# Moving the per-tile degree and surplus counts from VectorE to ScalarE accumulator outputs in the neighbour-max phase

A Trainium2 kernel in raw Bass, reviewed for correctness before it was run.

## The reference

~~~python
import numpy as np
import jax
import jax.numpy as jnp
def _softmax(x, axis=-1):
    return jax.nn.softmax(x, axis=axis)
def _gelu(x):
    return jax.nn.gelu(x, approximate=True)
def _silu(x):
    return jax.nn.silu(x)
def _sigmoid(x):
    return jax.nn.sigmoid(x)
def _layernorm(x, axis=-1, eps=1e-5):
    m = jnp.mean(x, axis=axis, keepdims=True)
    v = jnp.var(x, axis=axis, keepdims=True)
    return (x - m) / jnp.sqrt(v + eps)
def _scatter_add(tgt, idx, src, axis=0):
    return tgt.at[idx].add(src)
def _segment_sum(src, seg, n):
    return jax.ops.segment_sum(src, seg, n)
kernel_name = 'mk_adj_resnorm_d4_adj_128_d11013'
def setup_inputs(seed: int = 0):
    np.random.seed(seed)
    _w = jnp.asarray
    def _rec_inputs():
        import jax
        import jax.numpy as jnp
        _gk = jax.random.key(seed)
        x = -0.000929 + 1 * jax.random.normal(jax.random.fold_in(_gk, 1), (8192, 128), jnp.float32)
        _a = jax.random.bernoulli(jax.random.fold_in(_gk, 2), 0.00195312, (8192, 8192))
        _a = jnp.logical_or(_a, jnp.swapaxes(_a, -1, -2))
        _a = jnp.logical_or(_a, jnp.eye(8192, dtype=bool))
        adj = _a.astype(jnp.int32)
        return x, adj
    x, adj = _rec_inputs()
    def _L0_gnn_setup():
        import jax
        import jax.numpy as jnp
        import numpy as np
        from jax import lax
        N = 8192
        F = 128
        CHUNK = 64
        key = jax.random.key(seed)
        kx, ka = jax.random.split(key)
        X = jax.random.normal(kx, (N, F), dtype=jnp.float32)
        adj = jax.random.randint(ka, (N, N), 0, 2, dtype=jnp.int32)
        return {'X': X, 'adj': adj}
    _L0_gnn_all = _L0_gnn_setup()
    _L0_gnn_in = {k: v for k, v in _L0_gnn_all.items() if k in ()}
    del _L0_gnn_all
    def _L1_gnn_setup():
        import jax, jax.numpy as jnp
        import numpy as np
        N = 8192
        IN = 128
        OUT = 128
        THR = 0.0001
        ALPHA = 0.2
        NEG = -1000000000.0
        key = jax.random.key(seed)
        k1, k2, k3, k4 = jax.random.split(key, 4)
        inp = jax.random.normal(k1, (N, IN), jnp.float32)
        W = jax.random.normal(k2, (IN, OUT), jnp.float32) * (1.414 * np.sqrt(2.0 / (IN + OUT)))
        a = jax.random.normal(k3, (2 * OUT, 1), jnp.float32) * (1.414 * np.sqrt(2.0 / (2 * OUT + 1)))
        adj = jax.random.randint(k4, (N, N), 0, 2, jnp.int32)
        return {'input': inp, 'W': W, 'a': a, 'adj': adj, 'M': N}
    _L1_gnn_all = _L1_gnn_setup()
    _L1_gnn_in = {k: v for k, v in _L1_gnn_all.items() if k in ('W', 'a', )}
    del _L1_gnn_all
    def _L2_gnn_setup():
        import jax, jax.numpy as jnp
        import numpy as np
        N = 8192
        IN_F = 128
        OUT_F = 128
        ALPHA = 0.2
        NEG_FILL = -9000000000000000.0
        key = jax.random.key(seed)
        k_adj, k_h, k_w, k_a = jax.random.split(key, 4)
        adj = jax.random.randint(k_adj, (N, N), 0, 2, dtype=jnp.int32)
        h = jax.random.normal(k_h, (N, IN_F), dtype=jnp.float32)
        W = jax.random.normal(k_w, (IN_F, OUT_F), dtype=jnp.float32) * (2.0 / (IN_F + OUT_F)) ** 0.5
        a = jax.random.normal(k_a, (2 * OUT_F, 1), dtype=jnp.float32) * (2.0 / (2 * OUT_F + 1)) ** 0.5
        return {'adj': adj, 'h': h, 'W': W, 'a': a}
    _L2_gnn_all = _L2_gnn_setup()
    _L2_gnn_in = {k: v for k, v in _L2_gnn_all.items() if k in ('W', 'a', )}
    del _L2_gnn_all
    def _L3_gnn_setup():
        import jax, jax.numpy as jnp
        import numpy as np
        NEG_INF = -1000000000.0
        key = jax.random.key(seed)
        k1, k2, k3, k4 = jax.random.split(key, 4)
        N, Fin, Fout = (8192, 128, 128)
        h = jax.random.normal(k1, (N, Fin), dtype=jnp.float32)
        adj = jax.random.randint(k2, (N, N), 0, 2, dtype=jnp.int32)
        W = jax.random.normal(k3, (Fin, Fout), dtype=jnp.float32) * (1.0 / np.sqrt(Fin))
        a = jax.random.normal(k4, (2 * Fout,), dtype=jnp.float32) * (1.0 / np.sqrt(2 * Fout))
        return {'h': h, 'adj': adj, 'W': W, 'a': a}
    _L3_gnn_all = _L3_gnn_setup()
    _L3_gnn_in = {k: v for k, v in _L3_gnn_all.items() if k in ('W', 'a', )}
    del _L3_gnn_all
    return {
        "x": x,
        "adj": adj,
        "L1_gnn_W": _L1_gnn_in["W"],
        "L1_gnn_a": _L1_gnn_in["a"],
        "L2_gnn_W": _L2_gnn_in["W"],
        "L2_gnn_a": _L2_gnn_in["a"],
        "L3_gnn_W": _L3_gnn_in["W"],
        "L3_gnn_a": _L3_gnn_in["a"],
    }
def reference(x, adj, L1_gnn_W, L1_gnn_a, L2_gnn_W, L2_gnn_a, L3_gnn_W, L3_gnn_a):
    import jax
    import jax.numpy as jnp
    def _L0_gnn_ref(X, adj):
        import jax
        import jax.numpy as jnp
        import numpy as np
        from jax import lax
        N = 8192
        F = 128
        CHUNK = 64
        neg = jnp.finfo(X.dtype).min
        mask = adj != 0
        n, f = X.shape
        def body(_, mrows):
            vals = jnp.max(jnp.where(mrows[:, :, None], X[None, :, :], neg), axis=1)
            has_nbr = jnp.any(mrows, axis=1)
            return (None, jnp.where(has_nbr[:, None], vals, jnp.zeros((), X.dtype)))
        _, out = lax.scan(body, None, mask.reshape(n // CHUNK, CHUNK, n))
        return out.reshape(n, f)
    def _L1_gnn_ref(input, W, a, adj, M):
        import jax, jax.numpy as jnp
        import numpy as np
        N = 8192
        IN = 128
        OUT = 128
        THR = 0.0001
        ALPHA = 0.2
        NEG = -1000000000.0
        h = input @ W
        a_src = a[:OUT, 0]
        a_dst = a[OUT:, 0]
        e = jax.nn.leaky_relu((h[:M] @ a_src)[:, None] + (h @ a_dst)[None, :], negative_slope=ALPHA)
        valid = (adj[:M] > 0) & (h.sum(axis=1) != 0)[None, :]
        att = jax.nn.softmax(jnp.where(valid, e, NEG), axis=1)
        att = jnp.where(valid, att, 0.0)
        L = valid.sum(axis=1).astype(h.dtype)
        top = att.max(axis=1)
        attention = jnp.where(att >= THR, att, 0.0) * L[:, None]
        attention = jnp.where((top > THR)[:, None], attention, 0.0)
        h_prime = attention @ h
        return jax.nn.elu(h[:M] + h_prime)
    def _L2_gnn_ref(adj, h, W, a):
        import jax, jax.numpy as jnp
        import numpy as np
        N = 8192
        IN_F = 128
        OUT_F = 128
        ALPHA = 0.2
        NEG_FILL = -9000000000000000.0
        Wh = h @ W
        Wh1 = Wh @ a[:OUT_F, :]
        Wh2 = Wh @ a[OUT_F:, :]
        e = jax.nn.leaky_relu(Wh1 + Wh2.T, ALPHA)
        attention = jnp.where(adj > 0, e, jnp.float32(NEG_FILL))
        attention = jax.nn.softmax(attention, axis=1)
        h_prime = attention @ Wh
        return jax.nn.elu(h_prime)
    def _L3_gnn_ref(h, adj, W, a):
        import jax, jax.numpy as jnp
        import numpy as np
        NEG_INF = -1000000000.0
        Fout = W.shape[1]
        Wh = h @ W
        a1, a2 = (a[:Fout], a[Fout:])
        s_key = Wh @ a1
        s_qry = Wh @ a2
        e = jax.nn.leaky_relu(s_qry[:, None] + s_key[None, :], negative_slope=0.2)
        scores = jnp.where(adj > 0, e, jnp.float32(NEG_INF))
        attention = jax.nn.softmax(scores, axis=1)
        h_prime = attention @ Wh
        return jax.nn.elu(h_prime)
    x = _layernorm(x + _L0_gnn_ref(x, adj), axis=-1)
    x = _layernorm(x + _L1_gnn_ref(x, L1_gnn_W, L1_gnn_a, adj, 8192), axis=-1)
    x = _layernorm(x + _L2_gnn_ref(adj, x, L2_gnn_W, L2_gnn_a), axis=-1)
    x = _layernorm(x + _L3_gnn_ref(x, adj, L3_gnn_W, L3_gnn_a), axis=-1)
    return x
_drawn_inputs = setup_inputs
def setup_inputs(seed=0):
    import zlib
    import numpy as np
    out = dict(_drawn_inputs(seed))
    spreads = {}
    factors = {}
    for name, (base, spread) in spreads.items():
        noise = np.random.default_rng([zlib.crc32(name.encode()), seed]).standard_normal(out[name].shape)
        drawn = base * np.exp(spread * noise) if base else spread * noise
        out[name] = jnp.asarray(drawn.astype(out[name].dtype))
    for name, factor in factors.items():
        out[name] = (out[name] * factor).astype(out[name].dtype)
    return out
~~~

## The kernel before

This version passed the check below.

Parts that the change does not touch are left out, as marked.

~~~python
from contextlib import ExitStack
import concourse.bass as bass
from concourse import mybir
F32 = mybir.dt.float32
BF16 = mybir.dt.bfloat16
FP8 = mybir.dt.float8e4
I32 = mybir.dt.int32
U32 = mybir.dt.uint32
U8 = mybir.dt.uint8
U16 = mybir.dt.uint16
ALU = mybir.AluOpType
ACT = mybir.ActivationFunctionType
AXX = mybir.AxisListType.X
P = 128
N = 8192
F = 128
T = N // P
WORD = 16
WPG = P // WORD
COLS = 2 * WPG
NW = N // WORD
EXPONENT = 0x7F800000
TOP_BIT = 2.0 ** WORD
MORE = 8
DEEP = 4
SLOTS = 24
SIZES = (12, 3, 2, 2, 5)
GROUPS = len(SIZES)
FIRST = [sum(SIZES[:g]) for g in range(GROUPS)]
SURE = 2
HALF = SLOTS // 2
LATER = 2
SRT = (SLOTS + 7) // 8 * 8
CI = 512
NC = N // CI
TC = CI // P
STORE_AT = (0, 1, 3, 5)
STORES = TC * len(STORE_AT)
TRB = 8
PIECES = 4
PW = N // PIECES
HT = PW // P // TRB
COUNT_AT = {2: (0, 1), 3: (2,), 4: (3,), 5: (4,), 6: (5,), 7: (6, 7)}
BIG = 3.0e38
LOWEST_AT = 8
XQ = 4
SPLIT_BEHIND = {1: (0,), 2: (1, 2), 3: (3,)}
EPS = 1e-5
THR = 1e-4
TINY = 1e-30
QJ = T // 4
SPREAD_AT = 51
THETA_AT = 56
RATIO_AT = 8
CHAIN = 2
LN_EXP = "natural_log_exp_and_others"
STEPS_SET = "sigmoid_and_others"
WR = 8
BATCH = 8
AR = BATCH + 2
AHEAD_AT = 1
LAG = BATCH + 2
STEEP = 2.0 ** 30
EXPO_AT = 50
XW_AT = 36
NORM = 8
BEHIND = 4
WARM = 4
WARM_UP = 20
GXP = 8
WEIGHED_FIRST = 3
OWN_FIRST = tuple(range(1, T, 2))
OWN_AT = {12: 8, 24: 24, 34: 40, 46: 56}
OWN = tuple(OWN_AT.values())
# ... lines 75 to 78 left out
SPARE = []
SEMS = []
# ... lines 81 to 90 left out
class Phase:
# ... lines 92 to 96 left out
    def take(self, name):
        self.all.append(self.nc.alloc_semaphore(name=name))
# ... lines 99 to 148 left out
def neighbour_max(nc, x, adj, mask_t, x_ext, nm, deg, consts, constants):
    ident_b, ident, powers, code_no, firsts, row_no, sel, found, due, stats = consts
    nohas = found
    with ExitStack() as ctx:
        sb = lambda n, s, d: ctx.enter_context(nc.sbuf_tensor(n, s, d))
        sem = SEMS[0]
        adjb = sb("adjb", [P, PIECES, PW], I32)
        stage = sb("stage", [P, 2, T, CI], FP8)
        lone = sb("lone", [P, 2, 2, CI], FP8)
        top = sb("top", [P, 2, CI], F32)
        merged = sb("merged", [P, CI], F32)
        ring = sb("ring", [P, SLOTS, F], F32)
        xs = sb("xs", [P, 3, T, F], BF16)
        codes = sb("codes", [P, NW], F32)
        opens = sb("opens", [P, T, WPG], F32)
        top_bit = sb("top_bit", [P, 1], F32)
        keys = sb("keys", [P, NW + (DEEP - 1) * MORE], F32)
        many = sb("many", [P, MORE], F32)
        many_no = sb("many_no", [P, MORE], I32)
        many_high = sb("many_high", [P, DEEP - 1, MORE], F32)
        srt = sb("srt", [P, SRT], F32)
        bit = stats[:, 0:SRT, 1].bitcast(I32)
        base = sb("base", [P, SRT], I32)
        pad = sb("pad", [P, SRT], F32)
        junk = stats[:, :, 0]
        idx = sb("idx", [P, 2, SRT], U32)
        need = sb("need", [P, 2, 4], BF16)
        need_i = sb("need_i", [1, 2, 4], I32)
        missed = sb("missed", [P, 1], F32)
        missed_all = sb("missed_all", [P, 1], F32)
        flag = sb("flag", [P, 1], I32)
        ones = sb("ones", [P, 1], BF16)
        tp = [ctx.enter_context(nc.psum_tensor(f"tp{i}", [P, TRB, P], BF16)) for i in range(2)]
        tally = ctx.enter_context(nc.psum_tensor("tally", [P, T, COLS], F32))
        first_ps = ctx.enter_context(nc.psum_tensor("first_ps", [P, 2, CI], F32))
        sums = ctx.enter_context(nc.psum_tensor("sums", [P, 2, CI], F32))
        cnt, code_ps, before = tally[:, :, COLS - 1], tally[:, :, 0:WPG], tally[:, :, WPG:COLS - 1]
        spare_sums = tally[:, :, :].rearrange("p t c -> p (t c)")[:, 0:2 * CI].rearrange("p (a n) -> p a n", a=2)
        sums_of = lambda n, lasts: spare_sums if lasts and n > TC * 2 and n % 2 else sums[:, :, :]
        turned_ps = tp[1][:, :, :].rearrange("p a b -> p (a b)").bitcast(F32)
        need_ps = tp[1][0:1, 0, 0:8].bitcast(F32)
        high = keys[:, 0:NW]
        low_half = adjb[:, :, :].bitcast(BF16).rearrange("p h (n two) -> p h n two", two=2)[:, :, :, 0]
        constants_on_pool, constants_on_vector, again = constants(merged)
        x_in = [sem(f"x_in{k}") for k in range(XQ)]
        sel_made = sem("sel_made")
        x_copied = sem("x_copied")
        x_back = sem("x_back")
        rows_step = sem("rows_step")
        x_added = sem("x_added")
        split = sem("split")
        low_ready = sem("low_ready")
        low_in = sem("low_in")
        adj_in = [sem(f"adj_in{h}") for h in range(PIECES)]
        transposed = sem("transposed")
        evacuated = sem("evacuated")
        stage_out = [sem("stage_out0"), sem("stage_out1")]
        counted = sem("counted")
        opens_made = sem("opens_made")
        opens_free = sem("opens_free")
        cnt_used = sem("cnt_used")
        first_made = sem("first_made")
        lone_made = sem("lone_made")
        need_made = sem("need_made")
        need_summed = sem("need_summed")
        need_in = sem("need_in")
        sums_ready = sem("sums_ready")
        sums_used = sem("sums_used")
        top_turned = sem("top_turned")
        top_merged = sem("top_merged")
        top_used = sem("top_used")
        dve_step = sem("dve_step")
        side_step = sem("side_step")
        ring_step = sem("ring_step")
        idx_ready = sem("idx_ready")
        upper_free = sem("upper_free")
        lower_free = sem("lower_free")
        rest_free = sem("rest_free")
        gathered = sem("gathered")
# ... lines 228 to 239 left out
        FJ = 32
# ... lines 241 to 247 left out
        def _(sp):
            for h in range(PIECES):
                sp.dma_start(adjb[:, h, :], adj[0:P, h * PW:(h + 1) * PW]).then_inc(adj_in[h], 16)
            def rows(t):
                for h in range(PIECES):
                    hold(sp, transposed, (t - 1) * 8 + (h + 1) * HT)
                    sp.dma_start(adjb[:, h, :], adj[bass.ds(t * P, P), h * PW:(h + 1) * PW]).then_inc(adj_in[h], 16)
            for t in range(1, TC):
                for k in SPLIT_BEHIND[t]:
# ... lines 257 to 265 left out
            with sp.If(more != 0):
                with sp.Fori(0, T) as t:
                    hold(sp, fb_adj_used, t + 1)
                    sp.dma_start(fb_rows, adj[bass.ds(t * P, P), :]).then_inc(fb_adj, 16)
                    with sp.Fori(0, N // FJ) as s:
                        hold(sp, fb_step, (t * (N // FJ) + s) * 3 + 1)
# ... lines 272 to 275 left out
        def _(pool):
# ... lines 277 to 295 left out
            def gather(k, first, number, done):
                for s in range(first, first + number):
                    pool.indirect_dma_start(ring[:, s, :], None, x_ext,
                                            bass.IndirectOffsetOnAxis(ap=idx[:, k, s:s + 1], axis=0)).then_inc(done, 16)
            def report():
                extra.wait(0)
# ... lines 302 to 334 left out
            report()
            pool.wait_ge(x_back, 16)
            for quad in range(NC - 1):
                at = slice(quad * TC, (quad + 1) * TC)
                pool.wait_ge(rows_step, quad + 1)
                nc.gpsimd.tensor_tensor(out=nm[:, at, :], in0=nm[:, at, :], in1=x_again[:, at, :], op=ALU.add).then_inc(x_added, 1)
            pool.wait_ge(missed_ready, 1)
            nc.gpsimd.partition_all_reduce(missed_all[:, :], missed[:, :], P, bass.bass_isa.ReduceOp.max).then_inc(missed_shared, 1)
        @block.scalar
        def _(act):
            act.sem_inc(evacuated, 2)
            act.wait_ge(opens_free, 1)
            def lone_pair(p, b):
                hold(act, first_made, p + 1)
                nc.scalar.activation(lone[:, b, :, :], first_ps[:, :, :], ACT.Relu, saturate=False).then_inc(lone_made, 1)
            def phase(t, q, k, turn=True, needs=True, pairs=None, quad=None):
                if 1 <= t <= T:
                    act.wait_ge(counted, t)
                    nc.scalar.activation(opens[:, :, 1:WPG], before, ACT.Relu, bias=top_bit[:, 0:1], scale=-TOP_BIT).then_inc(opens_made, 1)
                for e in range(8):
                    if turn:
                        if k == 0 and e == 0:
                            if quad > 0:
                                act.wait_ge(stage_out[q], quad * STORES * 16)
                        hold(act, transposed, t * 8 + e + 1)
                        nc.scalar.activation(stage[:, q, e * TRB:(e + 1) * TRB, k * P:(k + 1) * P],
                                             tp[e % 2][:, :, :].bitcast(U16), ACT.Sign, saturate=False).then_inc(evacuated, 1)
                    if e == 0 and needs:
                        hold(act, need_summed, t - 1)
                        nc.scalar.activation(need_i[0:1, k % 2, :], need_ps, ACT.Copy).then_inc(need_in, 1)
                    if pairs is not None and e + 1 in pairs[1]:
                        lone_pair(pairs[0] + e + 1, (e + 1) % 2)
                    if e in STORE_AT and t >= TC:
                        store(t // TC - 1, k * len(STORE_AT) + STORE_AT.index(e))
            def store(quad, piece):
                if piece == 0:
                    act.wait_ge(evacuated, 2 + (quad + 1) * TC * 8)
# ... lines 372 to 386 left out
            act.wait_ge(missed_shared, 1)
            nc.scalar.activation(flag[:, :], missed_all[:, :], ACT.Copy).then_inc(flag_ready, 1)
        @block.tensor
        def _(pe):
# ... lines 391 to 472 left out
            for it in range(1, NC // 2):
                for q in range(2):
                    for k in range(TC):
                        phase((it * 2 + q) * TC + k, q, k, quad=it * 2 + q - 1)
            for k in range(TC):
                phase(T + k, 0, k, turns=False, needs=k < 2, quad=NC - 1)
            turn_top(NC - 1)
        @block.vector
        def _(dve):
            constants_on_vector(dve)
            dve.sem_inc(sums_used, 1)
            dve.sem_inc(cnt_used, 1)
            steps = Steps(dve, dve_step)
            side = Steps(dve, side_step)
            tree = Steps(dve, ring_step)
            nc.vector.memset(top[:, 0, 0:F], -BIG).then_inc(low_ready, 1)
            steps.do(nc.vector.memset(ones[:, :], 1.0))
            steps.do(nc.vector.memset(opens[:, :, :], TOP_BIT))
            nc.vector.memset(top_bit[:, :], TOP_BIT).then_inc(opens_free, 1)
            steps.do(nc.vector.memset(need[:, :, :], 0.0))
            def split_quarter(i):
                at = slice(i * T // XQ, (i + 1) * T // XQ)
                dve.wait_ge(x_in[i], 16)
                for k in range(3):
                    nc.vector.tensor_copy(xs[:, k, at, :], nm[:, at, :]).then_inc(split, 1)
                    dve.wait_ge(split, 5 * i + 2 * k + 1)
                    if k < 2:
                        nc.vector.tensor_tensor(out=nm[:, at, :], in0=nm[:, at, :], in1=xs[:, k, at, :], op=ALU.subtract).then_inc(split, 1)
                        dve.wait_ge(split, 5 * i + 2 * k + 2)
            def pair(p, n, lasts):
                sums = sums_of(n, lasts)
                if lasts and n > TC * 2:
                    hold(dve, sums_used, p + 1)
                hold(dve, sums_ready, p + 1)
                if n == 0:
                    nc.vector.tensor_copy(top[:, :, :], sums).then_inc(sums_used, 1)
                else:
                    nc.vector.tensor_tensor(out=top[:, :, :], in0=top[:, :, :], in1=sums, op=ALU.max).then_inc(sums_used, 1)
            def larger(to, first, second, number):
                tree.settle()
                return nc.vector.tensor_tensor(out=ring[:, to:to + number, :], in0=ring[:, first:first + number, :],
                                               in1=ring[:, second:second + number, :], op=ALU.max)
            def into(s, first, second):
                tree.settle()
                one = lambda i: nm[:, bass.ds(s, 1), :] if i is None else ring[:, i:i + 1, :]
                return nc.vector.tensor_tensor(out=nm[:, bass.ds(s, 1), :], in0=one(first), in1=one(second), op=ALU.max)
            def merge(quad):
                hold(dve, sums_used, (quad + 1) * (T // 2) + 1)
                nc.vector.tensor_tensor(out=merged[:, :], in0=top[:, 0, :], in1=top[:, 1, :], op=ALU.max).then_inc(top_merged, 1)
            def take_top(quad):
                hold(dve, top_turned, quad + 1)
                tiles = nm[:, bass.ds(quad * TC, TC), :].rearrange("p k f -> p (k f)")
                nc.vector.tensor_tensor(out=tiles, in0=tiles, in1=turned_ps, op=ALU.max).then_inc(top_used, 1)
            rows_done = Steps(dve, rows_step)
            def lowest_of(quad):
# ... lines 528 to 545 left out
            def phase(t, k, extracts=True, finishes=True, quad=None, tops=True):
# ... lines 547 to 550 left out
                def bits(ap):
                    return ap.bitcast(I32)
                def step(e):
                    if quad is not None:
                        pair(quad * 32 + 8 * k + e, 8 * k + e, quad == NC - 1)
                    if quad == NC - 1:
                        between(8 * k + e)
                x, y = codes[:, :], many[:, :]
                by_group = lambda ap: ap.rearrange("p (g w) -> p g w", w=WPG)
                if tops:
                    merge(quad - 1)
                if finishes:
                    hold(dve, gathered, (old + 1) * 16 * SIZES[0])
                    larger(0, 0, h // 2, h // 2).then_inc(upper_free, 1)
                if extracts:
                    hold(dve, counted, s + 1)
                    hold(dve, opens_made, s + 1)
                    steps.did(nc.vector.tensor_tensor(out=bits(by_group(high)), in0=bits(code_ps), in1=bits(opens[:, :, :]), op=ALU.bitwise_and))
                    side.did(nc.vector.tensor_scalar(junk, cnt, -1.0, 0.0, ALU.add, ALU.max))
                    side.did(nc.vector.tensor_reduce(deg[:, bass.ds(s, 1)], cnt, axis=AXX, op=ALU.add))
                if tops:
                    hold(dve, top_merged, quad)
                step(0)
                if tops:
                    take_top(quad - 1)
                if finishes:
                    hold(dve, upper_free, old + 2)
                    tree.did(larger(0, 0, h // 4, h // 4))
                if finishes:
                    tree.did(larger(0, 0, 1, 1))
                if extracts:
                    side.settle()
                    side.did(nc.vector.tensor_reduce(due[:, bass.ds(s, 1)], junk, axis=AXX, op=ALU.add))
                step(1)
                if extracts:
                    steps.settle()
                    side.settle()
                    nc.vector.tensor_tensor(out=by_group(x), in0=code_ps, in1=by_group(high), op=ALU.subtract).then_inc(cnt_used, 1)
                if finishes:
                    into(old, 0, 2).then_inc(lower_free, 1)
                if extracts:
                    hold(dve, cnt_used, s + 2)
                    steps.do(nc.vector.tensor_scalar(bits(high), bits(x), EXPONENT, None, ALU.bitwise_and))
                    steps.did(nc.vector.tensor_tensor(out=x, in0=x, in1=high, op=ALU.subtract))
                step(2)
                if extracts:
                    steps.settle()
                    steps.did(nc.vector.tensor_tensor(out=bits(x), in0=bits(x), in1=code_no[:, :], op=ALU.bitwise_or))
                    side.did(nc.vector.tensor_tensor(out=bits(high), in0=bits(high), in1=code_no[:, :], op=ALU.bitwise_or))
                    steps.settle()
                    steps.did(nc.vector.max(out=y, in_=x))
                step(3)
                if extracts:
                    steps.settle()
                    steps.did(nc.vector.tensor_scalar(many_no[:, :], bits(y), NW - 1, None, ALU.bitwise_and))
                if finishes:
                    hold(dve, rest_ready, old + 2)
                    tree.did(larger(h, h, h + h // 2, h // 2))
                if extracts:
                    steps.settle()
                    steps.did(nc.vector.tensor_tensor(out=bits(y), in0=bits(y), in1=many_no[:, :], op=ALU.bitwise_xor))
# ... lines 612 to 637 left out
                for r in range(1, SRT // 8):
# ... lines 639 to 643 left out
                    step(5 + r)
                if extracts:
                    steps.settle()
                    steps.did(nc.vector.tensor_scalar(bit, bits(srt[:, :]), 23, None, ALU.logical_shift_right))
                    steps.did(nc.vector.tensor_scalar(base[:, :], bits(srt[:, :]), NW - 1, 4, ALU.bitwise_and, ALU.logical_shift_left))
                    side.did(nc.vector.tensor_scalar(pad[:, :], srt[:, :], 1.0, TOP_BIT, ALU.is_ge, ALU.mult))
                    steps.settle()
                    steps.did(nc.vector.tensor_tensor(out=base[:, :], in0=base[:, :], in1=bit, op=ALU.add))
                    nc.vector.tensor_scalar(need[:, (k + 1) % 2, 0:GROUPS - SURE], srt[:, FIRST[SURE]:FIRST[-1] + 1:SIZES[SURE]], 1.0, None, ALU.is_ge).then_inc(need_made, 1)
                    side.settle()
                    side.did(nc.vector.tensor_reduce(found[:, bass.ds(s, 1)], pad[:, 0:SLOTS], axis=AXX, op=ALU.add))
                    steps.settle()
                    nc.vector.scalar_tensor_tensor(out=idx[:, (k + 1) % 2, :], in0=pad[:, :], scalar=row_no[:, 0:1], in1=base[:, :], op0=ALU.max, op1=ALU.min).then_inc(idx_ready, 1)
            for t in range(1, TC):
                phase(t, t, finishes=t >= 3)
                for i in SPLIT_BEHIND[t]:
                    split_quarter(i)
            dve.wait_ge(low_in, 16)
            for k in range(TC):
                phase(TC + k, k, quad=0, tops=False)
            for quad in range(2, NC):
                for k in range(TC):
                    phase(quad * TC + k, k, quad=quad - 1)
            for k in range(TC):
                phase(T + k, k, extracts=k < 1, finishes=k < 3, quad=NC - 1)
            merge(NC - 1)
            take_top(NC - 1)
            dve.wait_ge(top_used, NC)
            steps.settle()
            side.settle()
            steps.did(nc.vector.scalar_tensor_tensor(out=due[:, :], in0=due[:, :], scalar=TOP_BIT, in1=found[:, :], op0=ALU.mult, op1=ALU.not_equal))
            lowest_of(NC - 1)
            rows_done.settle()
            dve.wait_ge(x_back, 16)
            last = slice(T - TC, T)
            rows_done.did(nc.vector.tensor_tensor(out=nm[:, last, :], in0=nm[:, last, :], in1=x_again[:, last, :], op=ALU.add))
            steps.do(nc.vector.scalar_tensor_tensor(out=lowest, in0=lowest, scalar=0.0, in1=deg[:, :], op0=ALU.is_le, op1=ALU.mult))
            steps.do(nc.vector.tensor_scalar(lowest, lowest, 1.0, None, ALU.min))
            steps.do(nc.vector.tensor_tensor(out=due[:, :], in0=due[:, :], in1=lowest, op=ALU.max))
            nc.vector.tensor_reduce(missed[:, :], due[:, :], axis=AXX, op=ALU.max).then_inc(missed_ready, 1)
            steps.do(nc.vector.tensor_scalar(nohas[:, :], deg[:, :], 0.0, None, ALU.is_equal))
            row_statistics()
            dve.wait_ge(flag_ready, 1)
            for q in range(2):
                dve.wait_ge(stage_out[q], NC // 2 * STORES * 16)
            more = dve.value_load(flag[0:1, 0:1], min_val=0, max_val=1)
            with dve.If(more != 0):
# ... lines 691 to 693 left out
                with dve.Fori(0, T) as t:
                    hold(dve, fb_adj, (t + 1) * 16)
                    nc.vector.tensor_scalar(lim, fb_rows, 0.0, 2.0, ALU.not_equal, ALU.mult).then_inc(nm_done, 1)
                    hold(dve, nm_done, t * 3 + 1)
                    nc.vector.tensor_scalar(lim, lim, -1.0, BIG, ALU.add, ALU.mult).then_inc(nm_done, 1)
                    nc.vector.memset(ring[:, 0, :], -BIG).then_inc(nm_done, 1)
                    hold(dve, nm_done, t * 3 + 3)
                    with dve.Fori(0, chunks) as s:
                        n = (t * chunks + s) * 3 + 1
                        hold(dve, fb_x, (t * chunks + s + 1) * 16)
                        nc.vector.tensor_tensor(
                            out=tmp.rearrange("p (j f) -> p j f", f=F), in0=xb.rearrange("p (j f) -> p j f", f=F),
                            in1=lim[:, bass.ds(s * FJ, FJ)].unsqueeze(2).to_broadcast([P, FJ, F]), op=ALU.min).then_inc(fb_step, 1)
                        hold(dve, fb_step, n + 1)
                        nc.vector.tensor_reduce(ring[:, 1, :], tmp.rearrange("p (j f) -> p f j", f=F), axis=AXX, op=ALU.max).then_inc(fb_step, 1)
                        hold(dve, fb_step, n + 2)
                        nc.vector.tensor_tensor(out=ring[:, 0, :], in0=ring[:, 0, :], in1=ring[:, 1, :], op=ALU.max).then_inc(fb_step, 1)
                        hold(dve, fb_step, n + 3)
                    nc.vector.tensor_copy(nm[:, bass.ds(t, 1), :].rearrange("p o f -> p (o f)"), ring[:, 0, :]).then_inc(fb_adj_used, 1)
                    hold(dve, fb_adj_used, t + 2)
                rows_done.did(nc.vector.tensor_scalar(lowest, nohas[:, :], -1.0, 1.0, ALU.mult, ALU.add))
# ... lines 715 to 719 left out
def attention_layer(nc, layer, W, a_src, a_dst, mask_t, X, nohas, stats, rstd, ident, lastrow, dest, out=None):
    cut, fresh = layer == 1, layer <= 2
    with ExitStack() as ctx:
        sb = lambda n, s, d: ctx.enter_context(nc.sbuf_tensor(f"{n}_{layer}", s, d))
# ... lines 724 to 727 left out
        XT = sb("XT", [P, N], F32)
        GX = sb("GX", [P, T, F], F32)
# ... lines 730 to 733 left out
        D = sb("D", [P, 2], F32)
        nb = sb("nb", [P, 3], F32)
        E = sb("E", [P, T], F32)
        G = sb("G", [P, T], F32)
# ... lines 738 to 754 left out
        banks = [ctx.enter_context(nc.psum_tensor(f"bank{i}_{layer}", [P, 512], F32)) for i in range(8)]
# ... lines 756 to 760 left out
        with ExitStack() as pctx:
            psem = lambda n: SEMS[0](f"{n}_{layer}")
            psb = lambda n, s: pctx.enter_context(nc.sbuf_tensor(f"{n}_{layer}", s, F32))
            WT, A3, U3, sdh = psb("WT", [P, F]), psb("A3", [P, 3]), psb("U3", [P, 3]), psb("sdh", [P, T, 3])
            if cut:
                zcol = psb("zcol", [P, T])
                B = pctx.enter_context(nc.sbuf_tensor("B_1", [P, T], F32))
                low = pctx.enter_context(nc.sbuf_tensor("low_1", [P, 1], F32))
                rest = pctx.enter_context(nc.sbuf_tensor("rest_1", [P, T], F32))
# ... lines 770 to 776 left out
            NG = T // 4
# ... lines 778 to 786 left out
            def _(pool):
                pool.wait_ge(dm_sb, 1)
                nc.gpsimd.partition_all_reduce(D[:, 0:1 + cut], dm[:, 0:1 + cut], P, bass.bass_isa.ReduceOp.max).then_inc(d_all, 1)
            @block.tensor
            def _(pe):
# ... lines 792 to 833 left out
            def _(act):
                nc.scalar.preload_act_table_set(LN_EXP)
                if fresh:
                    act.wait_ge(eps_made, 1)
                    nc.scalar.activation(rstd[:, :], stats[:, :, 1], ACT.Ln, bias=epsc[:, 0:1]).then_inc(rstd_made, 1)
                    act.wait_ge(rstd_made, 1)
                    nc.scalar.activation(rstd[:, :], rstd[:, :], ACT.Exp, scale=-0.5).then_inc(rstd_made, 1)
                for g in range(NG):
                    act.wait_ge(tr, g + 1)
                    nc.scalar.activation(XT[:, g * CI:(g + 1) * CI], banks[g % 4][:, :], ACT.Copy).then_inc(ev, 1)
                act.wait_ge(nb_sb, 1)
                nc.scalar.activation(E[:, :], sdh[:, :, 1], ACT.Exp, bias=nb[:, 0:1], scale=0.8).then_inc(egb, 1)
                nc.scalar.activation(G[:, :], sdh[:, :, 1], ACT.Exp, bias=nb[:, 1:2], scale=0.2).then_inc(egb, 1)
                if cut:
                    nc.scalar.activation(B[:, :], sdh[:, :, 1], ACT.Exp, bias=nb[:, 2:3]).then_inc(egb, 1)
                    nc.scalar.activation(qcol[:, :], zcol[:, :], ACT.Exp, scale=-0.8).then_inc(egb, 1)
            @block.vector
            def _(dve):
# ... lines 852 to 884 left out
                if cut:
# ... lines 886 to 888 left out
                    s.do(nc.vector.tensor_tensor(out=dm[:, 1:2], in0=dm[:, 1:2], in1=low[:, :], op=ALU.max))
                nc.vector.tensor_reduce(dm[:, 0:1], sdh[:, :, 1], axis=AXX, op=ALU.max).then_inc(dm_sb, 1)
                dve.wait_ge(d_all, 1)
                for k, r in enumerate((-0.8, -0.2, -1.0)):
# ... lines 893 to 985 left out
        PO = CI // 2
# ... lines 987 to 1021 left out
        if cut:
            @block.gpsimd
            def _(pool):
                chain_steps = Tally(pool, chain)
                def next_parts(c):
                    nc.gpsimd.tensor_copy(now[:, :, :], colparts[:, bass.ds(c * TC, TC), :]).then_inc(now_made, 1)
                def next_rowq(c):
                    nc.gpsimd.tensor_copy(rowq[:, :, :], qz[:, bass.ds(c * TC, TC), :]).then_inc(rowq_made, 1)
                next_rowq(0)
                next_parts(0)
                def chunk(c, b):
# ... lines 1033 to 1041 left out
                    hold(pool, post_used, c + 1)
                    nc.gpsimd.tensor_copy(xt[:, :], XT[:, bass.ds(c * CI, CI)]).then_inc(xt_made, 1)
                with pool.Fori(0, NC // 2) as it:
                    chunk(it * 2, 0)
                    chunk(it * 2 + 1, 1)
        else:
            @block.gpsimd
            def _(pool):
                def for_lone(c, b):
                    nc.gpsimd.tensor_tensor(out=lone_part[:, b, :, :], in0=mean_w[:, :].unsqueeze(1).to_broadcast([P, TC, F]),
                                            in1=nohas[:, bass.ds(c * TC, TC)].unsqueeze(2).to_broadcast([P, TC, F]), op=ALU.mult).then_inc(lone_made, 1)
                for b in range(2):
                    for_lone(b, b)
# ... lines 1055 to 1059 left out
        def _(pe):
            def row_terms(c):
                if cut and (not isinstance(c, int) or c > 0):
                    hold(pe, th_done, c)
                nc.tensor.matmul(row_bank[:, :], Urep[:, :], XT[:, bass.ds(c * CI, CI)], start=True, stop=True).then_inc(z_ps, 1)
            def turn_parts(c):
                if not isinstance(c, int) or c > 0:
# ... lines 1067 to 1165 left out
        def _(act):
            def take(c, b):
                hold(act, w_used, WR + (c + 1) * T)
                hold(act, num_used, c + 1)
                nc.scalar.activation(num[:, :], acc[b][:, :], ACT.Copy).then_inc(num_ready, 1)
            def expo(c):
                hold(act, mn_done, c + 1)
                nc.scalar.activation(ex, ex, ACT.Exp).then_inc(ex_done, 1)
            def spread(c):
                hold(act, mv_made, (c + 1) * TC)
                nc.scalar.activation(rs[:, :], mv[:, :, 1], ACT.Ln, bias=epsc[:, 0:1]).then_inc(rs_made, 1)
                hold(act, rs_made, c * 2 + 1)
                nc.scalar.activation(rs[:, :], rs[:, :], ACT.Exp, scale=-0.5).then_inc(rs_made, 1)
            def chunk(c, b, first):
                hold(act, q_used, c + 1)
                hold(act, z_ps, c + 1)
                nc.scalar.activation(z[:, b, :], banks[7][:, :], ACT.Relu, bias=D[:, 0:1]).then_inc(z_made, 1)
                hold(act, z_made, c + 1)
                nc.scalar.activation(qb[:, b, :], z[:, b, :], ACT.Exp, scale=-0.8).then_inc(q_ready, 1)
# ... lines 1185 to 1188 left out
            def row_values(c, b):
                hold(act, parts_turned, c + 1)
                nc.scalar.activation(parts[0:3, :], parts_ps[:, :], ACT.Copy).then_inc(parts_made, 1)
                hold(act, q_used, c + 1)
                hold(act, z_ps, c + 1)
                nc.scalar.activation(qb[:, b, :], row_bank[:, :], ACT.Relu, bias=D[:, 0:1]).then_inc(z_made, 1)
                hold(act, z_made, c + 1)
                nc.scalar.activation(qb[:, b, :], qb[:, b, :], ACT.Exp, scale=-0.8).then_inc(q_ready, 1)
            def take_xw(c):
                hold(act, post_ps, c + 1)
                nc.scalar.activation(hp[:, :, :].rearrange("p k f -> p (k f)"), xw[:, :], ACT.Copy).then_inc(xw_made, 1)
            def limits(c, b, expo_of=None):
                nc.scalar.preload_act_table_set(STEPS_SET)
                slots = 0
                for j in range(T):
# ... lines 1204 to 1212 left out
                    hold(act, lifted, act_tiles_before(c, j) + 1)
                    nc.scalar.activation(above[:, j % AR, :], lift_ps[lift_bank(c, j)][:, :], ACT.Sigmoid, bias=offset[:, j:j + 1], saturate=False).then_inc(g_made, 1)
                if slots:
                    above_free.wait(slots)
                hold(act, g_used, AR + (c + 1) * T)
                hold(act, num_used, max(c, 1) if isinstance(c, int) else c)
                nc.scalar.activation(den7[:, :], banks[4][:, :], ACT.Copy).then_inc(den_sb, 1)
                nc.scalar.preload_act_table_set(LN_EXP)
                hold(act, den_turned, c + 1)
                hold(act, ratio_made, c + 1)
                nc.scalar.activation(den3[:, :, :].rearrange("p k n -> p (k n)"), den_ps, ACT.Copy).then_inc(den_taken, 1)
                hold(act, den_taken, c + 1)
                hold(act, rowq_made, c + 1)
                nc.scalar.activation(bsum[:, :], den3[:, :, 0], ACT.Copy, scale=THR, bias=TINY).then_inc(bsum_made, 1)
                hold(act, bsum_made, c + 1)
                for k in range(TC):
                    nc.scalar.activation(logs[:, k:k + 1], den3[:, k, 1:2], ACT.Ln, bias=bsum[:, k:k + 1], scale=rowq[:, k, 0:1]).then_inc(ln_done, 1)
                hold(act, ln_done, (c + 1) * TC)
                for k in range(TC):
                    nc.scalar.activation(over[:, k:k + 1], logs[:, k:k + 1], ACT.Relu, bias=rowq[:, k, 1:2], scale=-4.0).then_inc(over_made, 1)
                nc.scalar.activation(part8[:, :], logs[:, :], ACT.Copy, scale=0.8).then_inc(over_made, 1)
                hold(act, over_made, (c + 1) * (TC + 1))
                for k in range(TC):
                    nc.scalar.activation(limit[:, k:k + 1], over[:, k:k + 1], ACT.Exp, bias=part8[:, k:k + 1], scale=-0.8).then_inc(limit_made, 1)
                hold(act, theta_turned, c + 1)
                nc.scalar.activation(theta[:, b, :], theta_ps[:, :], ACT.Copy).then_inc(th_done, 1)
            def cut_chunk(c, b, first):
                if first:
# ... lines 1241 to 1267 left out
        def _(dve):
# ... lines 1269 to 1350 left out
            def chunk(c, b, first, last_chunk=False):
# ... lines 1352 to 1356 left out
                if cut:
# ... lines 1358 to 1369 left out
                    for j in range(T):
# ... lines 1371 to 1376 left out
                        nc.vector.scalar_tensor_tensor(out=w[:, j % WR, :], in0=q, scalar=E[:, j:j + 1], in1=u[:, j % 4, :],
                                                       op0=ALU.max, op1=ALU.mult).then_inc(w_made, 1)
                        if j in OWN_AT and not last_chunk:
                            own_mask(c + 1, 1 - b, OWN_AT[j])
# ... lines 1381 to 1384 left out
                else:
                    for j in range(T):
# ... lines 1387 to 1391 left out
                        nc.vector.scalar_tensor_tensor(out=w[:, j % WR, :], in0=q, scalar=E[:, j:j + 1], in1=m[:, b, j, :],
                                                       op0=ALU.max, op1=ALU.mult).then_inc(w_made, 1)
                        if j == 24 and not first:
                            post(c - 1, 1 - b)
# ... lines 1396 to 1409 left out
def program(nc, x, adj, W1, a1, W2, a2, W3, a3, out):
    mask_t = nc.dram_tensor("mask_t", [NC, P, T * CI], U8, kind="Internal").ap()
    x_ext = nc.dram_tensor("x_ext", [N + P, F], F32, kind="Internal").ap()
    with ExitStack() as ctx:
        SPARE[:] = [ctx.enter_context(nc.semaphore("spare"))]
        sb = lambda n, s, d: ctx.enter_context(nc.sbuf_tensor(n, s, d))
        X = sb("X", [P, T, F], F32)
# ... lines 1417 to 1423 left out
        with Phase(nc), ExitStack() as c0:
            sb0 = lambda n, s, d: c0.enter_context(nc.sbuf_tensor(n, s, d))
# ... lines 1426 to 1484 left out
_INS = ["x", "adj", "L1_gnn_W", "L1_gnn_a", "L2_gnn_W", "L2_gnn_a", "L3_gnn_W", "L3_gnn_a"]
def kernel(**inputs):
# ... lines 1487 to 1491 left out
    for name in _INS:
# ... lines 1493 to 1496 left out
        args.append(nc.dram_tensor(f"in_{name}", a.shape, mybir.dt.from_np(a.dtype), kind="ExternalInput").ap())
    out = nc.dram_tensor("out", (N, F), F32, kind="ExternalOutput").ap()
# ... lines 1499 to 1502 left out
~~~

## The change

The neighbour-max phase needs two row sums per adjacency tile from the count column of `tally`: the degree `deg` and the surplus `due`, the sum of max(count − 1, 0). VectorE used three instructions per tile for them. The change gives them to ScalarE, which already visits `tally` for `opens`: an in-place Copy and an in-place Relu with bias −1, each summed through `accum_out`. This shortens the VectorE chain of every extraction phase, and VectorE waits once, at the end, for all the sums.

~~~diff
--- before.py
+++ after.py
@@ -170,8 +170,9 @@
         bit = stats[:, 0:SRT, 1].bitcast(I32)
         base = sb("base", [P, SRT], I32)
         pad = sb("pad", [P, SRT], F32)
         junk = stats[:, :, 0]
+        minus_one = sb("minus_one", [P, 1], F32)
         idx = sb("idx", [P, 2, SRT], U32)
         need = sb("need", [P, 2, 4], BF16)
         need_i = sb("need_i", [1, 2, 4], I32)
         missed = sb("missed", [P, 1], F32)
@@ -205,8 +206,9 @@
         stage_out = [sem("stage_out0"), sem("stage_out1")]
         counted = sem("counted")
         opens_made = sem("opens_made")
         opens_free = sem("opens_free")
+        counts_kept = sem("counts_kept")
         cnt_used = sem("cnt_used")
         first_made = sem("first_made")
         lone_made = sem("lone_made")
         need_made = sem("need_made")
@@ -349,8 +351,11 @@
                 nc.scalar.activation(lone[:, b, :, :], first_ps[:, :, :], ACT.Relu, saturate=False).then_inc(lone_made, 1)
             def phase(t, q, k, turn=True, needs=True, pairs=None, quad=None):
                 if 1 <= t <= T:
                     act.wait_ge(counted, t)
+                    nc.scalar.activation(cnt, cnt, ACT.Copy, accum_out=deg[:, t - 1:t]).then_inc(counts_kept, 1)
+                    act.wait_ge(counts_kept, 2 * t - 1)
+                    nc.scalar.activation(cnt, cnt, ACT.Relu, bias=minus_one[:, 0:1], accum_out=due[:, t - 1:t]).then_inc(counts_kept, 1)
                     nc.scalar.activation(opens[:, :, 1:WPG], before, ACT.Relu, bias=top_bit[:, 0:1], scale=-TOP_BIT).then_inc(opens_made, 1)
                 for e in range(8):
                     if turn:
                         if k == 0 and e == 0:
@@ -487,8 +492,9 @@
             tree = Steps(dve, ring_step)
             nc.vector.memset(top[:, 0, 0:F], -BIG).then_inc(low_ready, 1)
             steps.do(nc.vector.memset(ones[:, :], 1.0))
             steps.do(nc.vector.memset(opens[:, :, :], TOP_BIT))
+            steps.do(nc.vector.memset(minus_one[:, :], -1.0))
             nc.vector.memset(top_bit[:, :], TOP_BIT).then_inc(opens_free, 1)
             steps.do(nc.vector.memset(need[:, :, :], 0.0))
             def split_quarter(i):
                 at = slice(i * T // XQ, (i + 1) * T // XQ)
@@ -565,10 +571,8 @@
                 if extracts:
                     hold(dve, counted, s + 1)
                     hold(dve, opens_made, s + 1)
                     steps.did(nc.vector.tensor_tensor(out=bits(by_group(high)), in0=bits(code_ps), in1=bits(opens[:, :, :]), op=ALU.bitwise_and))
-                    side.did(nc.vector.tensor_scalar(junk, cnt, -1.0, 0.0, ALU.add, ALU.max))
-                    side.did(nc.vector.tensor_reduce(deg[:, bass.ds(s, 1)], cnt, axis=AXX, op=ALU.add))
                 if tops:
                     hold(dve, top_merged, quad)
                 step(0)
                 if tops:
@@ -577,11 +581,8 @@
                     hold(dve, upper_free, old + 2)
                     tree.did(larger(0, 0, h // 4, h // 4))
                 if finishes:
                     tree.did(larger(0, 0, 1, 1))
-                if extracts:
-                    side.settle()
-                    side.did(nc.vector.tensor_reduce(due[:, bass.ds(s, 1)], junk, axis=AXX, op=ALU.add))
                 step(1)
                 if extracts:
                     steps.settle()
                     side.settle()
@@ -668,8 +669,9 @@
                 phase(T + k, k, extracts=k < 1, finishes=k < 3, quad=NC - 1)
             merge(NC - 1)
             take_top(NC - 1)
             dve.wait_ge(top_used, NC)
+            dve.wait_ge(counts_kept, 2 * T)
             steps.settle()
             side.settle()
             steps.did(nc.vector.scalar_tensor_tensor(out=due[:, :], in0=due[:, :], scalar=TOP_BIT, in1=found[:, :], op0=ALU.mult, op1=ALU.not_equal))
             lowest_of(NC - 1)
~~~

## The check

The check is the build for the chip, then a run in the instruction-level simulator with its race detector on. The run must end, and the outputs must be finite and agree with the reference within bounds. The ways it can end:

A. it passes
B. a data race: two accesses to the same memory (SBUF, PSUM or DRAM) that nothing orders, a PSUM bank conflict among them
C. a semaphore race: a wait that different increments can meet, or an increment or clear that is not ordered with a wait and can change what the wait sees
D. deadlock or hang: instructions wait on each other for ever, whether the build finds the cycle, the simulator stops, or the run times out
E. NaN or inf turns up in an output or on the way
F. wrong values: finite, but they differ from the reference by more than the check allows
G. a read of memory that was never written or still holds another tile's data, or an access out of bounds
H. the build refuses the kernel: no space, an operand or instruction that the hardware rules do not allow, or a check of the builder such as low-precision accumulation
I. the chip stops the program with an error

## The review, before the run

**PSUM `tally`, column `cnt` (the place that deserves the least trust).**
- PE writes the column, and ScalarE now reads and rewrites it after `act.wait_ge(counted, t)`.
- The Relu reads what the Copy wrote, so that read-after-write needs a wait. `act.wait_ge(counts_kept, 2 * t - 1)` gives it: 2(t−1) increments from earlier tiles plus one from this Copy.
- PE may overwrite `tally` once `cnt_used` rises. VectorE raises it after `hold(dve, opens_made, s + 1)`, and `opens_made` is attached to the third activation, not to the Relu.
- The Relu is therefore covered only because ScalarE finishes in order. The Trainium skill's PSUM page calls that queue strict FIFO and says attached updates fire on completion. A detector that gave no credit for this would report the Relu against the next matmul, or against VectorE's read of `code_ps` in the same banks.

**Bank conflicts.** `tally` is 64 × 16 fp32 = 4 KiB, two whole banks. ScalarE's three accesses lie between `counted` and `opens_made`, VectorE's between `opens_made` and `cnt_used`, and PE's after that. `spare_sums` reuses these banks only for n > 8 in the last quad, while the last extraction raises `cnt_used` after step 1 of that quad. ScalarE's guard `1 <= t <= T` keeps it out afterwards.

**Columns.** `before` is columns 8..14, `code_ps` is 0..7 and `cnt` is 15. Rewriting `cnt` does not change what the `opens` activation or VectorE reads. No visible VectorE line reads `cnt` any more.

**Written-bits.** ScalarE writes neither set nor clear them (the same PSUM page). Each tile's counts replace the previous tile's, so the rewritten values cannot leak into a later sum. The output is fp32, a legal PSUM write width.

**`deg` and `due`.** ScalarE phase t fills column t−1, the VectorE index s whose hold is `counted >= s + 1`. There are T = 64 tiles with two increments each, 128 in all, matching `dve.wait_ge(counts_kept, 2 * T)`. That wait precedes the visible reads of both tensors. Here t is a Python integer, as the existing `if 1 <= t <= T` requires.

**`minus_one`.** Its memset goes through `steps.do` before the `top_bit` memset that raises `opens_free`, and ScalarE waits for that before any phase. The value is initialised and visible.

**Removed settles.**
- The remaining `side.settle()` in step 1 can run with nothing pending in the first phase. `tree.settle()` inside the first `larger` already does so in the passing version.
- The previous phase's `found` reduction still settles there, before `pad` is rewritten.
- `junk` loses its visible users, which is harmless.

**Deadlock and semaphores.** ScalarE gains one wait, on its own earlier increment. VectorE's final wait depends on phases that already had to finish for `opens_made`. `counts_kept` has one incrementing engine and rising thresholds. It comes from the same `sem` allocator as the others.

**Numerics.** The counts are integers of at most 128 per block, so the fp32 sums are exact. Relu(cnt − 1) equals the old add −1, max 0. The `due * TOP_BIT != found` test sees the same values, so the fallback should not be triggered. The accumulator output has to start afresh at each instruction; that is its ordinary use, but no visible line confirms it.

**Space.** The visible SBUF tensors of this phase plus `X` come to about 207.6 thousand bytes per partition. The hidden constants add several thousand, against about 212,992 usable. Scratch such as `bit` is already folded into `stats`. Four more bytes, perhaps rounded up, probably fit, but this is the main build risk.

Chances: A 76%, B 9%, C 1%, D 1%, E 1%, F 3%, G 1%, H 7%, I 1%.

Forecast: A

## The result

The version passed the check.

## An earlier try

An earlier version of this change failed with a data race:

~~~text
PsumBankConflict: PSUM bank conflict (core 0): Activation READ(tally) and the earlier DVE READ(tally) both use PSUM bank 2, partitions 0-31, and nothing orders them: the earlier instruction is DVE instruction #15 and engine Activation is only synchronized with DVE instructions through #12. Two engines may not access one 2048-byte PSUM bank within the same 32-partition quadrant at the same time, reads included and whether or not their bytes overlap (here partitions 0-127 on DVE and 0-127 on Activation): the bank is one single-ported RAM per partition and the hardware does not arbitrate. On trn2 the NEFF runs to completion and NRT reports TRAINIUM_NC_ERROR_TYPE_PSUM_COLLISION (NRT_EXEC_COMPLETED_WITH_ERR, code 1004), a colliding read can return corrupted data and a colliding Activation or DVE write is mostly dropped; measured for every pairing of a PE write, an Activation read or write and a DVE read or write in one block, clean across quadrants and across banks. Order the two with a semaphore wait, or put them on different banks. (neuron-cc's scheduler fences such pairs, in a pass concourse does not run; Tile serializes the accesses to each PSUM bank.)
[cut]
~~~

From that version to this one:

~~~diff
--- before.py
+++ after.py
@@ -346,34 +346,33 @@
         def _(act):
             act.sem_inc(evacuated, 2)
             act.wait_ge(opens_free, 1)
             def lone_pair(p, b):
                 hold(act, first_made, p + 1)
                 nc.scalar.activation(lone[:, b, :, :], first_ps[:, :, :], ACT.Relu, saturate=False).then_inc(lone_made, 1)
             def phase(t, q, k, turn=True, needs=True, pairs=None, quad=None):
                 if 1 <= t <= T:
                     act.wait_ge(counted, t)
+                    nc.scalar.activation(cnt, cnt, ACT.Copy, accum_out=deg[:, t - 1:t]).then_inc(counts_kept, 1)
+                    act.wait_ge(counts_kept, 2 * t - 1)
+                    nc.scalar.activation(cnt, cnt, ACT.Relu, bias=minus_one[:, 0:1], accum_out=due[:, t - 1:t]).then_inc(counts_kept, 1)
                     nc.scalar.activation(opens[:, :, 1:WPG], before, ACT.Relu, bias=top_bit[:, 0:1], scale=-TOP_BIT).then_inc(opens_made, 1)
                 for e in range(8):
                     if turn:
                         if k == 0 and e == 0:
                             if quad > 0:
                                 act.wait_ge(stage_out[q], quad * STORES * 16)
                         hold(act, transposed, t * 8 + e + 1)
                         nc.scalar.activation(stage[:, q, e * TRB:(e + 1) * TRB, k * P:(k + 1) * P],
                                              tp[e % 2][:, :, :].bitcast(U16), ACT.Sign, saturate=False).then_inc(evacuated, 1)
                     if e == 0 and needs:
                         hold(act, need_summed, t - 1)
                         nc.scalar.activation(need_i[0:1, k % 2, :], need_ps, ACT.Copy).then_inc(need_in, 1)
-                    if e == 0 and 1 <= t <= T:
-                        nc.scalar.activation(cnt, cnt, ACT.Copy, accum_out=deg[:, t - 1:t]).then_inc(counts_kept, 1)
-                        act.wait_ge(counts_kept, 2 * t - 1)
-                        nc.scalar.activation(cnt, cnt, ACT.Relu, bias=minus_one[:, 0:1], accum_out=due[:, t - 1:t]).then_inc(counts_kept, 1)
                     if pairs is not None and e + 1 in pairs[1]:
                         lone_pair(pairs[0] + e + 1, (e + 1) % 2)
                     if e in STORE_AT and t >= TC:
                         store(t // TC - 1, k * len(STORE_AT) + STORE_AT.index(e))
             def store(quad, piece):
                 if piece == 0:
                     act.wait_ge(evacuated, 2 + (quad + 1) * TC * 8)
                 g = T // STORES
                 rows = mask_t[quad, :, piece * g * CI:(piece + 1) * g * CI]
~~~

## Which parts matter

Each of these was run through the same check:

- the change without its part at lines 353 to 353 (from `nc.scalar.activation(opens[:, :, 1:WPG], before, ACT.Relu, bias=top_bi`) of the kernel before: deadlocked ("DeadlockException: Deadlock detected! / simulate(): machine quiescent with 7 timeline(s) still parked — deadlock: /   core 0 I-1045: parked on SemWait { wait: SyncWait { sync_type: semaphore, id: 149, ant_name: Some("missed_ready"), wait_mode: sem_ge_imm, wait_value: Some(1), wait_reg: None }, receive_overhead_ns: 35 }")
- the change without its part at lines 491 to 491 (from `nc.vector.memset(top_bit[:, :], TOP_BIT).then_inc(opens_free, 1)`) of the kernel before: read memory that it had not written, or went out of bounds ("RuntimeError: Attempt to read data for sbuf tensor minus_one (id: 36) accessed memory that's uninitialized")

## Why

**The two banks of `tally`.** This is the riskiest place, and the earlier try decides it. `tally` is 64 × 16 fp32 per partition, 4 KiB, so it covers two banks. VectorE reads `code_ps` in both, and ScalarE reads and rewrites `cnt` in both.

In this version ScalarE's order per tile is `act.wait_ge(counted, t)`, the Copy, the wait on `counts_kept`, the Relu, then the `opens` activation with `.then_inc(opens_made, 1)`. VectorE touches `code_ps` only after `hold(dve, opens_made, s + 1)`. Every ScalarE access to the tile therefore lies before VectorE's first.

The earlier try had the same two instructions after `opens_made`, inside `if e == 0 and 1 <= t <= T:`. By then VectorE was already released. The tool reported "Activation READ(tally) and the earlier DVE READ(tally) both use PSUM bank 2". Both are reads, and `cnt` is column 15 while `code_ps` is columns 0 to 7. Neither fact helps, because a conflict is judged by bank and quadrant. From that version to this one the printed diff only moves these lines.

The same placement should also keep PE away, though PE's wait on `cnt_used` is in lines left out. VectorE raises `cnt_used` after its last read of `code_ps`, and that read comes after `opens_made`. In the earlier placement `cnt_used` alone would not have kept PE's next write behind the in-place rewrites. No clash with PE is in the printed report.

**The Relu has no direct wait against VectorE.** `opens_made` sits on the third activation, and `dve.wait_ge(counts_kept, 2 * T)` comes only after all phases. What orders the Relu before VectorE's reads is ScalarE's own in-order completion. The pass shows that the detector accepts this.

**Copy before Relu.** The Relu reads the column that the Copy writes. `act.wait_ge(counts_kept, 2 * t - 1)` allows 2(t−1) earlier increments plus this Copy's. A version without that wait was not run.

**Increments against the final wait.** T is 64, with two increments per tile, so 128 meets `2 * T`. With the ScalarE instructions left out, the run deadlocked. In VectorE's code that wait precedes the reduction carrying `.then_inc(missed_ready, 1)`. VectorE stops at the wait, and the printed timeline is parked on `missed_ready`, which `pool.wait_ge(missed_ready, 1)` needs.

**`minus_one`.** Its memset precedes the `top_bit` memset that raises `opens_free`, and ScalarE waits for `opens_free` before any phase. Without the memset the run stopped with "accessed memory that's uninitialized".

**What is not settled.** A wrong `due` would not necessarily show in the output. Unless it happened to match a `found` that was itself short, it would make `not_equal` true, raise the flag and take the slow recomputation under `dve.If(more != 0)`. A `deg` that is too large passes the visible tests unchanged wherever the true degree is positive, as the set diagonal of `adj` makes it here. The pass thus gives only weak evidence that each accumulator starts afresh, and none that the fast path was taken or that time was saved.

With `opens_made` behind the Relu, the final wait on `counts_kept` may no longer be needed for ordering. Removing it was not run.

## On a chip

The ordering of the Relu before VectorE's access to the same banks rests on ScalarE completing in order and on updates firing at completion. The Trainium skill's PSUM page states that ScalarE's queue is strict FIFO and that attached updates fire at completion; that ScalarE instructions also complete in order is inferred from this. No chip run is shown. Nothing shown measures the in-place PSUM rewrite combined with `accum_out` on a chip.

## The review in hindsight

The forecast of A was right. The deciding step was "ScalarE's three accesses lie between `counted` and `opens_made`, VectorE's between `opens_made` and `cnt_used`, and PE's after that". The earlier try, which broke exactly this interval, confirms that it was the place to test. The doubt about whether the detector credits in-order completion for the Relu was reasonable and is closed by the pass. The space risk is closed by the build.

One real gap remains. The review said the fallback "should not be triggered" but did not note that the fallback also hides errors. A wrong `due` beside a right `found` sends the kernel to a recomputation of the same values, so passing says little about the new sums. The lines with `not_equal`, `missed` and `dve.If(more != 0)` show this.

## What to carry to other kernels

When work on a PSUM tile moves to another engine, check that all of that engine's accesses start after the wait on the previous user of those banks and complete before the increment that releases the next user, reader or writer. Disjoint columns and read-only access do not excuse an overlap, because conflicts go by bank and 32-partition quadrant. Count the new semaphore's increments over all trips against the final wait, and check that each new constant is written before the signal its reader already waits for. Where a slow path recomputes the answer, a pass does not prove the sums that choose the path.
